# A change to a kernel

A Trainium2 kernel in raw Bass. Each change is traced through the code before it is run; then its result is given, and at the end why.

## The inputs

The reference program's inputs, by name, type and shape:

~~~text
L0_attn_x: float32 [4, 1024, 128]
L0_attn_Wq: float32 [128, 128]
L0_attn_bq: float32 [128]
L0_attn_Wk: float32 [128, 128]
L0_attn_bk: float32 [128]
L0_attn_Wv: float32 [128, 128]
L0_attn_bv: float32 [128]
L0_attn_Wo: float32 [128, 128]
L0_attn_bo: float32 [128]
L0_attn_rel_emb: float32 [32, 16]
L0_ffn_q_node_w: float32 [15, 128]
L0_ffn_q_node_b: float32 [15]
L0_ffn_q_w1: float32 [16, 128, 64]
L0_ffn_q_b1: float32 [16, 64]
L0_ffn_q_w2: float32 [16, 64, 128]
L0_ffn_q_b2: float32 [16, 128]
L0_ffn_k_node_w: float32 [15, 128]
L0_ffn_k_node_b: float32 [15]
L0_ffn_k_w1: float32 [16, 128, 64]
L0_ffn_k_b1: float32 [16, 64]
L0_ffn_k_w2: float32 [16, 64, 128]
L0_ffn_k_b2: float32 [16, 128]
L0_ffn_v_node_w: float32 [15, 128]
L0_ffn_v_node_b: float32 [15]
L0_ffn_v_w1: float32 [16, 128, 64]
L0_ffn_v_b1: float32 [16, 64]
L0_ffn_v_w2: float32 [16, 64, 128]
L0_ffn_v_b2: float32 [16, 128]
L1_attn_Wq: float32 [128, 128]
L1_attn_Wk: float32 [128, 128]
L1_attn_Wv: float32 [128, 128]
L1_ffn_W_r: float32 [128, 128]
L1_ffn_W_k: float32 [128, 128]
L1_ffn_W_v: float32 [128, 128]
L1_ffn_mu_r: float32 [128]
L1_ffn_mu_k: float32 [128]
~~~

## The kernel

This version passes the check below. Parts that the changes do not touch are left out, as marked.

~~~python
from contextlib import ExitStack
import concourse.bass as bass
from concourse import mybir
ALU = mybir.AluOpType
ACT = mybir.ActivationFunctionType
AXX = mybir.AxisListType.X
F32 = mybir.dt.float32
BF16 = mybir.dt.bfloat16
P = 128
B = 4
T = 1024
D = 128
# ... lines 13 to 15 left out
TPB = T // P
CH = 512
# ... lines 18 to 39 left out
class Mem:
# ... lines 41 to 44 left out
    def ps(self, name, shape, dt=F32):
        return self.ctx.enter_context(self.nc.psum_tensor(f"{self.tag}_{name}", shape, dt))
# ... lines 47 to 61 left out
def load_weights(nc, m, g, ins):
# ... lines 63 to 72 left out
    psW = m.ps("psW", [P, 8, D])
    psN = m.ps("psN", [P, 512])
    psE = m.ps("psE", [P, 512])
    psF = [m.ps(f"psF{i}", [P, CH]) for i in range(2)]
# ... lines 77 to 93 left out
    with nc.Block() as block:
# ... lines 95 to 114 left out
        def _(act):
            n = 0
            with nc.allow_non_contiguous_dma(reason="columns of biases, once"):
# ... lines 118 to 121 left out
                for f, nm in enumerate("qkv"):
                    act.dma_start(g["b1"][:, f, :], ins[f"L0_ffn_{nm}_b1"].rearrange("(m l) h -> (l h) m", l=2)).then_inc(loaded_misc, 16)
            act.dma_start(g["bv"][:, :], bcast("L0_attn_bv")).then_inc(loaded_misc, 16)
            act.dma_start(g["bo"][:, :], bcast("L0_attn_bo")).then_inc(loaded_misc, 16)
            for f, nm in enumerate("qkv"):
                act.dma_start(g["node_b"][:, f * NODES:(f + 1) * NODES], bcast(f"L0_ffn_{nm}_node_b")).then_inc(loaded_misc, 16)
                act.dma_start(g["w1"][:, f, :].rearrange("d (l h) -> d l h", l=LEAVES), ins[f"L0_ffn_{nm}_w1"].rearrange("l d h -> d l h")).then_inc(loaded_misc, 16)
                act.dma_start(g["w2"][:, f, :, :], ins[f"L0_ffn_{nm}_w2"].rearrange("(m l) h o -> (l h) m o", l=2)).then_inc(loaded_misc, 16)
            act.wait_ge(zeroed, 1)
            for f, nm in enumerate("qkv"):
                r = SELROW + f * LEAVES
                act.dma_start(b2f[r:r + LEAVES, f, :], ins[f"L0_ffn_{nm}_b2"]).then_inc(loaded_b2, 16)
            act.wait_ge(bias_ready, 1)
            act.activation(erow[:, :], psE[0:HEADS, 0:ERW], ACT.Exp, scale=HEAD_SCALE).then_inc(erow_ready, 1)
            act.wait_ge(transposed, 1)
            act.activation(g["w_a"][:, :, :], psW[:, 0:4, :], ACT.Copy).then_inc(copied, 1)
            act.activation(g["w_d"][:, :, :], psW[:, 4:7, :], ACT.Copy).then_inc(copied, 1)
            act.activation(g["node_wT"][:, :], psN[:, 0:FF * NODES], ACT.Copy).then_inc(copied, 1)
            act.wait_ge(copied, 3)
            for i in range(HEADS // 2):
                act.wait_ge(flipped, i + 1)
                act.activation(g["ebias"][:, 2 * i:2 * i + 2, :].rearrange("p h q -> p (h q)"), psF[i % 2][:, :], ACT.Copy).then_inc(flip_taken, 1)
# ... lines 144 to 146 left out
        def _(pool):
            st = Steps(pool, made)
            st.did(pool.memset(identf[:, :], 0.0))
            st.did(pool.memset(g["identb"][:, :], 0.0))
# ... lines 151 to 153 left out
            st.did(pool.memset(g["masknegT"][:, :], 0.0))
            st.did(pool.memset(g["leafx"][:, :], -NEG))
            st.settle()
            for t in (identf, g["identb"]):
# ... lines 158 to 165 left out
            st.did(pool.affine_select(out=g["masknegT"][:, :], in_=g["masknegT"][:, :], compare_op=ALU.is_ge, fill=NEG, base=0,
# ... lines 167 to 203 left out
def pipeline(eng, stages, count=NCH):
    most = max(lag for _, lag in stages)
    start = most + 2 + most % 2
    def step(n, u, static):
        for stage, lag in stages:
            if not static:
# ... lines 210 to 260 left out
def project_heads(nc, m, g, w, biased):
# ... lines 262 to 266 left out
    psT = [m.ps(f"psT{u}", [P, CH]) for u in range(2)]
    psQK = [m.ps(f"psQK{u}", [P, 2, CH]) for u in range(2)]
    psV = [m.ps(f"psV{u}", [P, TPC, D]) for u in range(2)]
# ... lines 270 to 275 left out
    with nc.Block() as block:
        @block.vector
        def _(dve):
# ... lines 279 to 281 left out
                norm.scale(dve, c, u, transposed, early)
            def values(c, u, early):
                dve.wait_ge(qkv_done, c + 1)
                v_all = g["v_all"][:, :, :, :].rearrange("p h (c t) e -> p h c t e", t=TPC)
                for t in range(TPC):
                    vout = v_all[:, :, c, t, :]
                    vin = psV[u][:, t, :].rearrange("p (h e) -> p h e", h=HEADS)
                    if biased:
                        last = dve.tensor_tensor(vout, vin, g["bv"][:, :].rearrange("p (h e) -> p h e", h=HEADS), ALU.add)
                    else:
                        last = dve.tensor_copy(vout, vin)
                last.then_inc(v_taken, 1)
            def lows(c, u, early):
                dve.wait_ge(mid_ready, c + 1)
                dve.tensor_tensor(parts[u][:, :, 2, :], rest[:, u], parts[u][:, :, 1, :], ALU.subtract).then_inc(lo_ready, 1)
            pipeline(dve, [(scale, 1), (statistics, 0), (values, 3), (lows, 4)])
        @block.gpsimd
        def _(pool):
            def rests(c, u, early):
                wait_alone(pool, hi_ready, c + 1, passed)
                pool.tensor_tensor(rest[:, u], qk[:, u], parts[u][:, :, 0, :], ALU.subtract).then_inc(rest_ready, 1)
            pipeline(pool, [(rests, 3)])
        @block.scalar
        def _(act):
            def root(c, u, early):
                norm.take_root(act, c, u)
            def turned(c, u, early):
                act.wait_ge(transposed, c + 1)
                if not early:
                    act.wait_ge(qkv_done, c - 1)
                act.activation(xnT[:, u, :], psT[u][:, :], ACT.Copy).then_inc(xnT_ready, 1)
            def highs(c, u, early):
                act.wait_ge(qkv_done, c + 1)
                if not early:
                    act.wait_ge(rest_ready, c - 1)
                for i in range(2):
                    if biased:
                        ins = act.activation(qk[:, u, i, :], psQK[u][:, i, :], ACT.Identity, bias=g["bias_qk"][:, i:i + 1])
                    else:
                        ins = act.activation(qk[:, u, i, :], psQK[u][:, i, :], ACT.Copy, scale=HEAD_SCALE if i == 0 else 1.0)
                ins.then_inc(qk_ready, 1)
                act.wait_ge(qk_ready, c + 1)
                if not early:
                    act.wait_ge(stored[u], (c - u) * (8 * STORES))
                act.activation(parts[u][:, :, 0, :], qk[:, u], ACT.Copy).then_inc(hi_ready, 1)
            def mids(c, u, early):
                act.wait_ge(rest_ready, c + 1)
                act.activation(parts[u][:, :, 1, :], rest[:, u], ACT.Copy).then_inc(mid_ready, 1)
            pipeline(act, [(turned, 1), (root, 0), (highs, 3), (mids, 4)])
        @block.tensor
        def _(pe):
            def turn(c, u, early):
                pe.wait_ge(norm.xn_ready, c + 1)
                if not early:
                    pe.wait_ge(xnT_ready, c - 1)
                for t in range(TPC):
                    last = pe.transpose(psT[u][:, t * P:(t + 1) * P], norm.xn[:, u, t, :], g["identf"][:, :])
                last.then_inc(transposed, 1)
            def project(c, u, early):
                pe.wait_ge(xnT_ready, c + 1)
                if not early:
                    pe.wait_ge(qk_ready, c - 1)
                    pe.wait_ge(v_taken, c - 1)
                for i in range(2):
                    pe.matmul(psQK[u][:, i, :], w[:, i, :], xnT[:, u, :], start=True, stop=True)
                for t in range(TPC):
                    last = pe.matmul(psV[u][:, t, :], xnT[:, u, t * P:(t + 1) * P], w[:, 2, :], start=True, stop=True)
                last.then_inc(qkv_done, 1)
            pipeline(pe, [(turn, 1), (project, 2)])
        @block.sync
        def _(sp):
            def store(part, ready):
                def run(c, u, early):
                    sp.wait_ge(ready, c + 1)
                    at = (c - u) * (HSZ // 2) + u * CH
                    q = bass.AP(g["q_dram"].tensor, at + part * HD * T, [[B * HSZ, HEADS], [T, HD], [1, CH]])
                    sp.dma_start(q, parts[u][:, 0, part, :]).then_inc(stored[u], 16)
                    k = bass.AP(g["k_dram"].tensor, at + part * T, [[B * HSZ, HEADS], [PARTS * T, HD], [1, CH]])
                    sp.dma_start(k, parts[u][:, 1, part, :]).then_inc(stored[u], 16)
                return run
# ... lines 362 to 376 stand in the diff
    def near(kb):
        return kb * P, min(T, kb * P + (NEAR if causal else P))
    def query_tile(k):
        return k if causal else TPB - 1 - k
    def place(qb):
        return 2 * qb if qb < TPB // 2 else 2 * (TPB - 1 - qb) + 1
    qS = [m.sb(f"qS{u}", [P, T], BF16) for u in range(B)]
    kS = [m.sb(f"kS{u}", [P, T], BF16) for u in range(B)]
    probs = [m.sb(f"probs{p}", [P, TPB, T]) for p in range(2)]
    masked = [m.sb(f"masked{p}", [P, TPB, P]) for p in range(2)] if not causal else None
    v_ones = [m.sb(f"v_ones{p}", [P, TPB, VW]) for p in range(2)]
    v_only = [m.sb(f"v_only{p}", [P, TPB, VW]) for p in range(2)] if not causal else None
    ones_only = m.sb("ones_only", [P, VW]) if not causal else None
    mx = m.sb("mx", [P, 2, TPB])
    NMP = 2 if causal else 3
    nm = m.sb("nm", [P, 2, NMP, TPB], BF16)
    mrow = [m.sb(f"mrow{p}", [NMP * TPB, P], BF16) for p in range(2)]
    if not causal:
        nm_rest = m.sb("nm_rest", [P, 2, TPB])
        unused = m.sb("unused", [P, 2, T])
# ... lines 397 to 405 stand in the diff
    o_stored = [m.sem(f"o_stored{p}") for p in range(2)]
    maxima_done = m.sem("maxima_done")
    max_taken = m.sem("max_taken")
    nm_hi, nm_ready = m.sem("nm_hi"), m.sem("nm_ready")
    later_done, later_kept = m.sem("later_done"), m.sem("later_kept")
    nm_steps = m.sem("nm_steps")
    rows_done, rows_taken = m.sem("rows_done"), m.sem("rows_taken")
    scores_done = m.sem("scores_done")
    exp_done = m.sem("exp_done")
    near_done = m.sem("near_done")
    v_staged, passed = m.sem("v_staged"), m.sem("passed")
    pv_done, o_taken = m.sem("pv_done"), m.sem("o_taken")
    def program(eng, step):
        for u in range(B):
            step(u, u, u)
        with eng.Fori(1, HEADS - 1) as h:
            for u in range(B):
                step(h * B + u, u, None)
        for u in range(B):
            step(NG - B + u, u, NG - B + u)
    with nc.Block() as block:
        @block.sync
        def _(sp):
            sp.wait_ge(cleared, 1)
            def load_s(n, u):
                q = bass.AP(g["q_dram"].tensor, n * HSZ, [[T, PARTS * HD], [0, PARTS], [1, T]])
                sp.dma_start(qS[u][0:SROWS, :], q).then_inc(s_loaded[u], 16)
                k = bass.AP(g["k_dram"].tensor, n * HSZ, [[0, PARTS], [T, HD * PARTS], [1, T]])
                sp.dma_start(kS[u][0:SROWS, :], k).then_inc(s_loaded[u], 16)
            def load_r(n, u):
                sp.wait_ge(rows_taken, n + 1)
                sp.dma_start(qS[u][MROW:MROW + NMP, :].rearrange("s (q w) -> s q w", w=P), mrow[u % 2][:, :]).then_inc(r_loaded[u], 16)
            for n in range(3):
                load_s(n, n)
            load_r(0, 0)
            def step(n, u, known):
                if known is None or known < NG - 3:
                    if known != 0:
                        sp.wait_ge(scores_done, n * UNITS)
                    load_s(n + 3, (u + 3) % B)
                if known is None or known < NG - 1:
                    load_r(n + 1, (u + 1) % B)
                if known != 0:
                    sp.wait_ge(o_taken, n)
                    sp.dma_start(store_at(n - 1), oT[(u + 1) % 2][:, :]).then_inc(o_stored[(u + 1) % 2], 16)
            def store_at(n):
                return bass.AP(g["o_dram"].tensor, n * (VW * T), [[2 * P, 4], [T, VW], [1, 2 * P]])
            program(sp, step)
            sp.wait_ge(o_taken, NG)
            sp.dma_start(store_at(NG - 1), oT[1][:, :]).then_inc(o_stored[1], 16)
            for p in range(2):
                sp.wait_ge(o_stored[p], 16 * NG // 2)
        @block.vector
        def _(dve):
            for u in range(B):
                dve.memset(qS[u][:, :].bitcast(F32), 0.0)
                last = dve.memset(kS[u][:, :], 1.0)
            last.then_inc(cleared, 1)
            def maxima(n, p, static):
                for k in range(TPB):
                    qb = query_tile(k)
                    dve.wait_ge(maxima_done, n * TPB + k + 1)
                    w = (qb + 1) * P if causal else T
                    if k == 0 and (static is None or static >= 2):
                        dve.wait_ge(nm_ready, n - 1)
                        if not causal:
                            dve.wait_ge(later_done, (n - 1) * TPB)
                    dve.tensor_reduce(mx[:, p, qb:qb + 1], psM[k % 2][:, 0:w], AXX, ALU.max, negate=not causal).then_inc(max_taken, 1)
                if not causal:
                    return
                dve.wait_ge(max_taken, (n + 1) * TPB)
                if static is None or static >= 2:
                    dve.wait_ge(rows_done, n - 1)
                dve.tensor_scalar(nm[:, p, 0, :], mx[:, p, :], -1.0, None, ALU.mult).then_inc(nm_hi, 1)
                dve.wait_ge(nm_hi, n + 1)
                dve.scalar_tensor_tensor(nm[:, p, 1, :], mx[:, p, :], -1.0, nm[:, p, 0, :], ALU.mult, ALU.subtract).then_inc(nm_ready, 1)
            for n in range(2):
                maxima(n, n, n)
            def step(n, u, known):
                if known is None or known < NG - 2:
                    maxima(n + 2, u % 2, None if known is None else known + 2)
            program(dve, step)
        @block.gpsimd
        def _(pool):
            for p in range(2):
                pool.memset(v_ones[p][:, :, :], 0.0)
                if not causal:
                    pool.memset(v_only[p][:, :, :], 0.0)
            if not causal:
                pool.memset(ones_only[:, :], 0.0)
            pool.memset(mrow[0][:, :], 0.0).then_inc(pool_ready, 1)
            pool.wait_ge(pool_ready, 1)
            if not causal:
                pool.memset(ones_only[:, HD:2 * HD], 1.0)
            pool.memset(v_ones[0][:, :, HD:2 * HD], 1.0)
            pool.memset(v_ones[1][:, :, HD:2 * HD], 1.0).then_inc(pool_ready, 1)
            def stage_v(n, p):
                src = g["v_all"][:, :, :, :].rearrange("p h (b t) e -> p (h b) t e", b=B)[:, n, :, :]
                ins = pool.tensor_copy(v_ones[p][:, :, 0:HD], src)
                if not causal:
                    ins = pool.tensor_copy(v_only[p][:, :, 0:HD], src)
                ins.then_inc(v_staged, 1)
            def minus_maxima(n, p, static):
                st = Steps(pool, nm_steps, n * 3)
                wait_alone(pool, max_taken, (n + 1) * TPB, passed)
                if static is None or static >= 2:
                    wait_alone(pool, rows_done, n - 1, passed)
                st.did(pool.tensor_copy(nm[:, p, 0, :], mx[:, p, :]))
                st.settle_alone(passed)
                st.did(pool.tensor_tensor(nm_rest[:, p, :], mx[:, p, :], nm[:, p, 0, :], ALU.subtract))
                st.settle_alone(passed)
                st.did(pool.tensor_copy(nm[:, p, 1, :], nm_rest[:, p, :]))
                st.settle_alone(passed)
                pool.tensor_tensor(nm[:, p, 2, :], nm_rest[:, p, :], nm[:, p, 1, :], ALU.subtract).then_inc(nm_ready, 1)
            def keep_later(n, p):
                pool.wait_ge(later_done, (n + 1) * TPB)
                pool.tensor_copy(g["later"][:, n, :], later[:, p, :]).then_inc(later_kept, 1)
            pool.wait_ge(pool_ready, 2)
            stage_v(0, 0)
            if not causal:
                minus_maxima(0, 0, 0)
                keep_later(0, 0)
            def step(n, u, known):
                p = u % 2
                more = known is None or known < NG - 1
                if not causal and more:
                    minus_maxima(n + 1, 1 - p, None if known is None else known + 1)
                for kb in range(TPB):
                    a, z = near(kb)
                    wait_alone(pool, exp_done, n * UNITS + first_unit[kb + 1], passed)
                    if causal:
                        pool.tensor_tensor(probs[p][:, kb, a:z], probs[p][:, kb, a:z], ebias_of(n, u, z - a), ALU.mult).then_inc(near_done, 1)
                    else:
                        if kb == 0 and (known is None or known >= 2):
                            pool.wait_ge(pv_done, n - 1)
                        pool.tensor_tensor(masked[p][:, kb, 0:z - a], probs[p][:, kb, a:z], g["tri"][:, 0:z - a], ALU.mult).then_inc(near_done, 1)
                    if kb == 1 and not causal and more:
                        keep_later(n + 1, 1 - p)
                    if kb == LAG and more:
                        if known != 0:
                            pool.wait_ge(pv_done, n)
                        stage_v(n + 1, 1 - p)
            def ebias_of(n, u, w):
                return g["ebias"][:, n // B if isinstance(n, int) else (n - u) // B, 0:w]
            program(pool, step)
        @block.scalar
        def _(act):
            def take_rows(n, u, static):
                p = u % 2
                act.wait_ge(rows_done, n + 1)
# ... lines 556 to 562 stand in the diff
                act.wait_ge(max_taken, n * TPB + k + 1)
                if static is None or static * TPB + k >= 2:
                    act.wait_ge(later_done, n * TPB + k - 1)
                if k == 0 and (static is None or static >= 2):
                    act.wait_ge(later_kept, n - 1)
                act.activation(unused[:, k % 2, 0:T - a], psM[k % 2][:, a:T], ACT.Exp, bias=mx[:, p, qb:qb + 1],
                               accum_out=later[:, p, place(qb):place(qb) + 1]).then_inc(later_done, 1)
            act.wait_ge(pool_ready, 1)
            if not causal:
                for k in range(TPB):
                    sum_later(0, k, 0, 0)
            take_rows(0, 0, 0)
            if not causal:
                for k in range(TPB - 1):
                    sum_later(1, k, 1, 1)
            def take_o(n, p, static):
                act.wait_ge(pv_done, n + 1)
# ... lines 580 to 600 stand in the diff
                        take_o(n - 1, 1 - p, None if known is None else known - 1)
            program(act, step)
            take_o(NG - 1, 1, NG - 1)
        @block.tensor
        def _(pe):
            def max_scores(n, u, k, static):
                qb = query_tile(k)
                if static is None or static > 0 or k >= 2:
                    pe.wait_ge(max_taken, n * TPB + k - 1)
                    if not causal:
                        pe.wait_ge(later_done, n * TPB + k - 1)
                if k == 0:
                    pe.wait_ge(s_loaded[u], (n - u + B) * (32 // B))
                w = (qb + 1) * P if causal else T
                for h in range(-(-w // CH)):
                    a, z = h * CH, min((h + 1) * CH, w)
                    holds_diagonal = causal and z == w
                    last = pe.matmul(psM[k % 2][:, a:z], qS[u][0:MROW, qb * P:(qb + 1) * P], kS[u][0:MROW, a:z], start=True, stop=not holds_diagonal)
                if causal:
                    last = pe.matmul(psM[k % 2][:, w - P:w], g["identb"][:, :], g["maskneg"][:, :], start=False, stop=True)
                last.then_inc(maxima_done, 1)
            def max_rows(n, p, static):
# ... lines 623 to 641 stand in the diff
                    pe.wait_ge(v_staged, n + 1)
                    if static is None or static > 0:
                        pe.wait_ge(o_taken, n)
                if causal:
                    pe.wait_ge(near_done, n * TPB + kb + 1)
                    for c in range(4):
                        out = psO[c * VW:(c + 1) * VW, 0:2 * P]
                        pr = probs[p][:, kb, :].rearrange("p (q w) -> p q w", w=P)
                        if kb <= c:
                            last = pe.matmul(out.rearrange("p (q w) -> p q w", w=P), v_ones[p][:, kb, :], pr[:, c:TPB - c:TPB - 1 - 2 * c, :],
                                             start=kb == 0, stop=False, tile_position=(0, c * VW))
                        elif kb <= TPB - 1 - c:
                            b = TPB - 1 - c
                            last = pe.matmul(out[:, P:2 * P], v_ones[p][:, kb, :], pr[:, b, :],
                                             start=False, stop=kb == TPB - 1 - c, tile_position=(0, c * VW))
                    if kb == TPB - 1:
                        last.then_inc(pv_done, 1)
                    return
                pe.wait_ge(exp_done, n * UNITS + first_unit[kb + 1])
                pr = probs[p][:, kb, :].rearrange("p (q w) -> p q w", w=P)
                for c in range(4):
                    out = psO[c * VW:(c + 1) * VW, 0:2 * P]
                    if kb == 0 and c == 0:
                        pe.matmul(out.rearrange("p (q w) -> p q w", w=P), ones_only[:, :], pr[:, 0:TPB:TPB - 1, :],
                                  start=True, stop=False, tile_position=(0, 0))
                        pe.matmul(out[:, P:2 * P], v_only[p][:, 0, :], pr[:, TPB - 1, :], start=False, stop=False, tile_position=(0, 0))
                    elif kb < c:
                        pe.matmul(out.rearrange("p (q w) -> p q w", w=P), v_ones[p][:, kb, :], pr[:, c:TPB - c:TPB - 1 - 2 * c, :],
                                  start=kb == 0, stop=False, tile_position=(0, c * VW))
                    elif kb < TPB - 1 - c:
                        pe.matmul(out[:, P:2 * P], v_ones[p][:, kb, :], pr[:, TPB - 1 - c, :], start=False, stop=False, tile_position=(0, c * VW))
                if kb < TPB - 1:
                    return
                for c in range(1, 4):
                    if c < SUM_DIAGONAL:
                        pe.matmul(psO[c * VW:(c + 1) * VW, 0:P], ones_only[:, :], probs[p][:, c, c * P:(c + 1) * P],
                                  start=False, stop=False, tile_position=(0, c * VW))
                pe.wait_ge(near_done, (n + 1) * TPB)
                for half in range(2):
                    for c in range(4):
                        qb = TPB - 1 - c if half else c
                        last = pe.matmul(psO[c * VW:(c + 1) * VW, half * P:(half + 1) * P], v_only[p][:, qb, :], masked[p][:, qb, :],
                                         start=False, stop=half == 1, tile_position=(0, c * VW))
                last.then_inc(pv_done, 1)
            pe.wait_ge(cleared, 1)
            for n in range(2):
                for qb in range(TPB):
                    max_scores(n, n, qb, n)
                if n == 0:
                    max_rows(0, 0, 0)
# ... lines 692 to 700 stand in the diff
                        values(n, p, kb - LAG, known)
                    elif known != 0:
                        values(n - 1, 1 - p, kb - LAG + TPB, None if known is None else known - 1)
            program(pe, step)
            for kb in range(TPB - LAG, TPB):
                values(NG - 1, 1, kb, NG - 1)
class Gather:
    def __init__(self, nc, m, g):
        self.g = g
        self.den = m.sb("den", [P, B * T * HEADS // P])
        self.rden = m.sb("rden", [P, B * T * HEADS // P])
        self.num = [m.sb(f"num{i}", [P, T]) for i in range(2)]
        self.inv = [m.sb(f"inv{i}", [P, T]) for i in range(2)]
        self.den_loaded, self.rden_ready, self.rden_stored = m.sem("den_loaded"), m.sem("rden_ready"), m.sem("rden_stored")
        self.loaded = [m.sem(f"heads_loaded{i}") for i in range(B)]
        self.att_ready = m.sem("att_ready")
    def reciprocals(self, dve):
        dve.wait_ge(self.den_loaded, 16)
        dve.reciprocal(self.rden[:, :], self.den[:, :]).then_inc(self.rden_ready, 1)
    def divide(self, pool, c, u, att):
        b = c // CPB
        num, inv = (t[b % 2][:, :].rearrange("p (c q w) -> p c q w", q=2, w=P) for t in (self.num, self.inv))
        for k in range(TPC):
            at = k if u == 0 else TPC - 1 - k
            last = pool.tensor_tensor(att[:, u, k, :], num[:, at, u, :], inv[:, at, u, :], ALU.mult)
        last.then_inc(self.att_ready, 1)
    def load(self, sp):
        g, o, r = self.g, self.g["o_dram"].tensor, self.g["r_dram"].tensor
        half = T // 2
        sp.dma_start(self.den[:, :], bass.AP(o, HD * T, [[VW * T, HEADS * B], [half, 2], [1, half]])).then_inc(self.den_loaded, 16)
        for b in range(2):
            self.load_num(sp, b)
        sp.wait_ge(self.rden_ready, 1)
        sp.dma_start(bass.AP(r, 0, [[half, P], [1, half]]), self.rden[:, :]).then_inc(self.rden_stored, 16)
        sp.wait_ge(self.rden_stored, 16)
        for b in range(B):
            if b >= 2:
                sp.wait_ge(self.att_ready, (b - 1) * CPB)
                self.load_num(sp, b)
            sp.dma_start(self.inv[b % 2][:, :], bass.AP(r, b * T, [[B * T, HEADS], [0, HD], [1, T]])).then_inc(self.loaded[b], 16)
    def load_num(self, sp, b):
        o = self.g["o_dram"].tensor
        sp.dma_start(self.num[b % 2][:, :], bass.AP(o, b * (VW * T), [[B * VW * T, HEADS], [T, HD], [1, T]])).then_inc(self.loaded[b], 16)
def add_projected(nc, m, g):
    norm, gather = Norm(m, g["x"]), Gather(nc, m, g)
    att = m.sb("att", [P, 2, TPC, P])
    xnT_now = m.sb("xnT_now", [P, 2, CH])
    NN = FF * NODES
    score = m.sb("score", [P, TPC, NN])
    bits = m.sb("bits", [P, TPC, NN])
    nbits = m.sb("nbits", [P, TPC, NN])
    way = [m.sb(f"way{i}", [P, TPC, FF, 2 ** (i + 1)]) for i in range(DEPTH - 1)]
    sel = m.sb("sel", [P, 2, TPC, P])
    psY = [m.ps(f"psY{u}", [P, TPC, D]) for u in range(2)]
    psT = [m.ps(f"psT{u}", [P, CH]) for u in range(2)]
    psN = [m.ps(f"psN{u}", [P, TPC, NN]) for u in range(2)]
    psL = m.ps("psL", [P, CH])
    projected, added, bias_added = m.sem("projected"), m.sem("added"), m.sem("bias_added")
    transposed, xnT_ready = m.sem("transposed"), m.sem("xnT_ready")
    noded, sel_ready, sel_turned, sel_taken = m.sem("noded"), m.sem("sel_ready"), m.sem("sel_turned"), m.sem("sel_taken")
    route_steps, cleared = m.sem("route_steps"), m.sem("cleared")
    ROUTE = 3 + DEPTH
    with nc.Block() as block:
        @block.sync
        def _(sp):
            gather.load(sp)
        @block.gpsimd
        def _(pool):
            def bias(c):
                xs = g["x"][:, c * TPC:(c + 1) * TPC, :]
                pool.tensor_tensor(xs, xs, g["bo"][:, :].unsqueeze(1).to_broadcast([P, TPC, D]), ALU.add).then_inc(bias_added, 1)
            def divide(c):
                b, u = c // CPB, c % CPB
                if u == 0:
                    pool.wait_ge(gather.loaded[b], 32)
                if c >= 2:
                    pool.wait_ge(projected, c - 1)
                gather.divide(pool, c, u, att)
            AHEAD = 4
            for c in range(AHEAD):
                bias(c)
            for c in range(NCH):
                divide(c)
                if c + AHEAD < NCH:
                    bias(c + AHEAD)
        @block.vector
        def _(dve):
# ... lines 788 to 798 left out
            def route(c, u, early):
# ... lines 800 to 824 left out
                assert st.n == ROUTE
# ... lines 826 to 828 left out
        def _(act):
            def root(c, u, early):
                norm.take_root(act, c, u)
            def turned(c, u, early):
# ... lines 833 to 835 left out
                act.activation(xnT_now[:, u, :], psT[u][:, :], ACT.Copy).then_inc(xnT_ready, 1)
                act.activation(g["xnT_all"][:, bass.ds(c * CH, CH)], psT[u][:, :], ACT.Copy).then_inc(xnT_ready, 1)
            def selected(c, u, early):
                act.wait_ge(sel_turned, c + 1)
                act.activation(g["selT"][:, bass.ds(c * CH, CH)], psL[:, :], ACT.Copy).then_inc(sel_taken, 1)
            pipeline(act, [(turned, 2), (root, 1), (selected, 4)])
        @block.tensor
        def _(pe):
# ... lines 844 to 864 left out
            def select(c, u, early):
                pe.wait_ge(sel_ready, c + 1)
                if not (early and isinstance(c, int) and c == 0):
# ... lines 868 to 872 left out
def trees(nc, m, g):
# ... lines 874 to 876 left out
    psH = [m.ps(f"psH{i}", [P, CH]) for i in range(2)]
    psO = [m.ps(f"psO{i}", [P, CH]) for i in range(2)]
    psV = m.ps("psV", [P, CH])
# ... lines 880 to 882 left out
    LAG = 2
    with nc.Block() as block:
# ... lines 885 to 893 left out
        def _(pe):
            def body(f, b, u, first):
                c = b * CPB + u + f * NCH
                toks = bass.ds(b * T + u * CH, CH)
                for i in range(HID + LAG):
# ... lines 899 to 905 left out
                    if i >= LAG:
                        j = i - LAG
                        pe.wait_ge(hid_ready, c * HID + j + 1)
                        if j == 0 and not (first or (isinstance(b, int) and b == 0 and f == 0)):
                            pe.wait_ge(out_taken, c - 1)
                        pe.matmul(psO[u][:, :], g["w2"][:, f, j, :], hid[j % NH][:, :], start=j == 0, stop=False).then_inc(used, 1)
                for part in range(PARTS):
                    last = pe.matmul(psO[u][:, :], g["b2p"][:, part, f, :], g["selT"][:, toks], start=False, stop=part == PARTS - 1)
# ... lines 914 to 933 left out
        def _(dve):
            dve.sem_inc(v_taken, 1)
            def body(f, b, u, first):
                c = b * CPB + u + f * NCH
                dve.wait_ge(out_done, c + 1)
                if f < FF - 1:
                    dve.tensor_copy(g["qkT"][:, f, bass.ds(b * T + u * CH, CH)], psO[u][:, :]).then_inc(out_taken, 1)
                else:
                    dve.tensor_copy(vT[:, :], psO[u][:, :]).then_inc(out_taken, 1)
# ... lines 943 to 945 left out
def attend_wide(nc, m, g):
    SC = float(D) ** -0.5
    qs = m.sb("qs", [P, T])
    probs = [m.sb(f"probs{i}", [P, T]) for i in range(2)]
    turned = [m.sb(f"turned{i}", [P, T]) for i in range(2)]
    mx, nmx, den, rden = m.sb("mx", [P, 2]), m.sb("nmx", [P, 2]), m.sb("den", [P, 2]), m.sb("rden", [P, 2])
    psS = [m.ps(f"psS{i}", [P, T]) for i in range(2)]
    psT = m.ps("psT", [P, 2, CH])
    psY = m.ps("psY", [P, CH])
    q_staged, scored, max_taken, shift_ready = m.sem("q_staged"), m.sem("scored"), m.sem("max_taken"), m.sem("shift_ready")
    exp_done, flipped, valued, added, rden_ready = (m.sem(n) for n in ("exp_done", "flipped", "valued", "added", "rden_ready"))
# ... lines 957 to 961 left out
    with nc.Block() as block:
        @block.tensor
        def _(pe):
            def score(b, qb, first):
# ... lines 966 to 968 left out
                if not first or qb >= 2:
                    pe.wait_ge(exp_done, n - 1)
                for h in range(2):
                    last = pe.matmul(psS[qb % 2][:, h * CH:(h + 1) * CH], qs[:, qb * P:(qb + 1) * P],
                                     g["qkT"][:, 1, bass.ds(b * T + h * CH, CH)], start=True, stop=True)
                last.then_inc(scored, 1)
            def turn(b, qb, first):
                n = b * TPB + qb
                pe.wait_ge(exp_done, n + 1)
                for h in range(2):
                    if not first or qb:
                        pe.wait_ge(flip_taken[h], n)
                    for k in range(4):
                        kb = 4 * h + k
                        last = pe.transpose(psT[:, h, k * P:(k + 1) * P], probs[qb % 2][:, kb * P:(kb + 1) * P], g["identf"][:, :])
# ... lines 984 to 1012 left out
        def _(dve):
            def body(b, first):
                def shift(qb):
# ... lines 1016 to 1018 left out
                    dve.tensor_reduce(mx[:, p:p + 1], psS[p][:, :], AXX, ALU.max).then_inc(max_taken, 1)
                    dve.wait_ge(max_taken, n + 1)
                    if not first or qb >= 2:
                        dve.wait_ge(exp_done, n - 1)
# ... lines 1023 to 1046 left out
        def _(act):
            def body(b, first):
                def exponentials(qb):
# ... lines 1050 to 1055 left out
                    act.activation(probs[p][:, :], psS[p][:, :], ACT.Exp, bias=nmx[:, p:p + 1], scale=SC,
                                   accum_out=den[:, p:p + 1]).then_inc(exp_done, 1)
                exponentials(0)
                for qb in range(TPB):
# ... lines 1060 to 1063 left out
                    act.activation(turned[qb % 2][:, 0:CH], psT[:, 0, :], ACT.Copy).then_inc(flip_taken[0], 1)
# ... lines 1065 to 1067 left out
def finish_layers(nc, m, g, out):
# ... lines 1069 to 1080 left out
    psA = m.ps("psA", [P, TPC, D])
    psT = [m.ps(f"psT{u}", [P, CH]) for u in range(2)]
    psK = m.ps("psK", [P, CH])
    psR = [m.ps(f"psR{u}", [P, CH]) for u in range(2)]
    psV = [m.ps(f"psV{u}", [P, CH]) for u in range(2)]
# ... lines 1086 to 1090 left out
    with nc.Block() as block:
# ... lines 1092 to 1174 left out
        def _(act):
            def root(c, u, early):
                norm.take_root(act, c, u)
            def turned(c, u, early):
# ... lines 1179 to 1182 left out
                act.activation(xT[u][:, 1:1 + CH], psT[u][:, :], ACT.Copy).then_inc(xT_ready, 1)
            def earlier(c, u, early):
# ... lines 1185 to 1187 left out
                for i in range(2):
                    last = act.activation(prev[:, u, i, :], xT[u][:, 0:CH], ACT.Copy, scale=omm[:, i:i + 1])
                last.then_inc(prev_ready, 1)
            def gates(c, u, early):
# ... lines 1192 to 1198 left out
                act.activation(gate[:, u, :], psR[u][:, :], ACT.Sigmoid).then_inc(gate_ready, 1)
            pipeline(act, [(earlier, 3), (gates, 4), (turned, 2), (root, 1)])
        @block.tensor
        def _(pe):
# ... lines 1203 to 1206 left out
            def untransposed(c, u, early):
                pe.wait_ge(gather.att_ready, c + 1)
                if not (isinstance(c, int) and c == 0):
# ... lines 1210 to 1220 left out
            def keys(c, u, early):
                pe.wait_ge(mix_ready, c + 1)
                if not (isinstance(c, int) and c == 0):
# ... lines 1224 to 1227 left out
                for t in range(TPC):
                    last = pe.matmul(psR[u][:, t * P:(t + 1) * P], mix[:, u, 0, t * P:(t + 1) * P], g["w_d"][:, 0, :], start=True, stop=True)
# ... lines 1230 to 1238 left out
def build(nc, ins, out, phases=99):
    ctx = ExitStack()
    with ctx:
        gm = Mem(nc, ctx, "g")
        g = {
            "x": gm.sb("x", [P, NT, D]),
            "identf": gm.sb("identf", [P, P]), "identb": gm.sb("identb", [P, P], BF16),
# ... lines 1246 to 1250 left out
            "masknegT": gm.sb("masknegT", [P, P], BF16),
# ... lines 1252 to 1319 left out
~~~

## The check

Each version is built for the chip and then run in the instruction-level simulator with its race detector on. The run must end, and the outputs must be finite and agree with the reference within bounds. A version can fail by a data race, a semaphore race, a deadlock, NaN or inf, wrong values, a read of memory that it has not written, or a refusal by the build. The simulator fills memory that was never written with NaN and refuses most reads of bytes that still belong to an earlier tile.

## Change 1, to the kernel above

~~~diff
--- before.py
+++ after.py
@@ -362,15 +362,17 @@
             pipeline(sp, [(store(0, hi_ready), 0), (store(1, mid_ready), 1), (store(2, lo_ready), 1)])
             for u in range(2):
                 sp.wait_ge(stored[u], 16 * STORES * NCH // 2)
+PEO, ACO = 0, 0
 def attend_heads(nc, m, g, causal):
     SUM_DIAGONAL = TPB // 2
-    ROWS_AT = 1 if causal else 3
     NG = HEADS * B
     LAG = 3
+    ROWS_AT = LAG
     halves = [[h for h in range(2) if (h + 1) * CH > kb * P] for kb in range(TPB)]
     first_unit = [sum(len(x) for x in halves[:kb]) for kb in range(TPB + 1)]
     UNITS = first_unit[-1]
-    assert UNITS % 2 == 0
+    NS = 3
+    assert UNITS % NS == 0
     def columns(kb, h):
         lo = max(h * CH, kb * P)
         return lo, (h + 1) * CH
@@ -397,9 +399,9 @@
         later = m.sb("later", [P, 2, TPB])
     oT = [m.sb(f"oT{p}", [P, 2 * P]) for p in range(2)]
     psM = [m.ps(f"psM{i}", [P, T]) for i in range(2)]
-    psS = [m.ps(f"psS{i}", [P, CH]) for i in range(2)]
+    psS = [m.ps(f"psS{i}", [P, CH]) for i in range(NS)]
     psO = m.ps("psO", [P, CH])
-    psR = m.ps("psR", [P, CH])
+    psR = psO[:, 2 * P:3 * P]
     cleared, pool_ready = m.sem("cleared"), m.sem("pool_ready")
     s_loaded = [m.sem(f"s_loaded{u}") for u in range(B)]
     r_loaded = [m.sem(f"r_loaded{u}") for u in range(B)]
@@ -556,7 +558,7 @@
                 if static is None or static >= 2:
                     m2 = (u + 2) % B
                     act.wait_ge(r_loaded[m2], (n - 2 - m2 + B) * (16 // B))
-                act.activation(mrow[p][:, :], psR[0:NMP * TPB, 0:P], ACT.Copy).then_inc(rows_taken, 1)
+                act.activation(mrow[p][:, :], psR[0:NMP * TPB, :], ACT.Copy).then_inc(rows_taken, 1)
             def sum_later(n, k, p, static):
                 qb = query_tile(k)
                 a = qb * P if qb >= SUM_DIAGONAL else (qb + 1) * P
@@ -580,21 +582,27 @@
                 if static is None or static >= 2:
                     act.wait_ge(o_stored[p], (n - p) * 8)
                 act.activation(oT[p][:, :], psO[:, 0:2 * P], ACT.Copy).then_inc(o_taken, 1)
+            def later_part(n, p, kb, known):
+                if kb == 0 and (known is None or known < NG - 1):
+                    sum_later(n + 1, TPB - 1, 1 - p, None if known is None else known + 1)
+                if kb >= 1 and (known is None or known < NG - 2):
+                    sum_later(n + 2, kb - 1, p, None if known is None else known + 2)
             def step(n, u, known):
                 p = u % 2
                 for kb in range(TPB):
-                    if not causal:
-                        if kb == 0 and (known is None or known < NG - 1):
-                            sum_later(n + 1, TPB - 1, 1 - p, None if known is None else known + 1)
-                        if kb >= 1 and (known is None or known < NG - 2):
-                            sum_later(n + 2, kb - 1, p, None if known is None else known + 2)
+                    if not causal and ACO == 0:
+                        later_part(n, p, kb, known)
                     for i, h in enumerate(halves[kb]):
                         a, z = columns(kb, h)
                         unit = first_unit[kb] + i
                         act.wait_ge(scores_done, n * UNITS + unit + 1)
                         if kb == 0 and i == 0 and (known is None or known >= 2):
                             act.wait_ge(pv_done, n - 1)
-                        act.activation(probs[p][:, kb, a:z], psS[unit % 2][:, a - h * CH:z - h * CH], ACT.Exp).then_inc(exp_done, 1)
+                        act.activation(probs[p][:, kb, a:z], psS[unit % NS][:, a - h * CH:z - h * CH], ACT.Exp).then_inc(exp_done, 1)
+                        if ACO == 1 and i == 0 and not causal:
+                            later_part(n, p, kb, known)
+                    if ACO == 2 and not causal:
+                        later_part(n, p, kb, known)
                     if kb == ROWS_AT and (known is None or known < NG - 1):
                         take_rows(n + 1, (u + 1) % B, None if known is None else known + 1)
                     if kb == 2 and known != 0:
@@ -623,19 +631,19 @@
                 pe.wait_ge(nm_ready, n + 1)
                 if static is None or static > 0:
                     pe.wait_ge(rows_taken, n)
-                pe.matmul(psR[0:NMP * TPB, 0:P], nm[:, p, :, :].rearrange("p s q -> p (s q)"), g["identb"][:, :], start=True, stop=True).then_inc(rows_done, 1)
+                pe.matmul(psR[0:NMP * TPB, :], nm[:, p, :, :].rearrange("p s q -> p (s q)"), g["identb"][:, :], start=True, stop=True).then_inc(rows_done, 1)
             def scores(n, u, kb, static):
                 if kb == 0:
                     pe.wait_ge(r_loaded[u], (n - u + B) * (16 // B))
                 for i, h in enumerate(halves[kb]):
                     a, z = columns(kb, h)
                     unit = first_unit[kb] + i
-                    if static is None or static > 0 or unit >= 2:
-                        pe.wait_ge(exp_done, n * UNITS + unit - 1)
+                    if static is None or static > 0 or unit >= NS:
+                        pe.wait_ge(exp_done, n * UNITS + unit + 1 - NS)
                     masks = causal and i == 0
-                    last = pe.matmul(psS[unit % 2][:, a - h * CH:z - h * CH], kS[u][:, kb * P:(kb + 1) * P], qS[u][:, a:z], start=True, stop=not masks)
+                    last = pe.matmul(psS[unit % NS][:, a - h * CH:z - h * CH], kS[u][:, kb * P:(kb + 1) * P], qS[u][:, a:z], start=True, stop=not masks)
                     if masks:
-                        last = pe.matmul(psS[unit % 2][:, a - h * CH:a - h * CH + P], g["identb"][:, :], g["masknegT"][:, :], start=False, stop=True)
+                        last = pe.matmul(psS[unit % NS][:, a - h * CH:a - h * CH + P], g["identb"][:, :], g["masknegT"][:, :], start=False, stop=True)
                     last.then_inc(scores_done, 1)
             def values(n, p, kb, static):
                 if kb == 0:
@@ -692,9 +700,10 @@
             def step(n, u, known):
                 p = u % 2
                 for kb in range(TPB):
-                    scores(n, u, kb, known)
+                    if PEO == 0 or causal: scores(n, u, kb, known)
                     if known is None or known < NG - 2:
                         max_scores(n + 2, (u + 2) % B, kb, None)
+                    if PEO == 1 and not causal: scores(n, u, kb, known)
                     if kb == ROWS_AT and (known is None or known < NG - 1):
                         max_rows(n + 1, 1 - p, None)
                     if kb >= LAG:
~~~

### Trace

1. Hunks in order.
 - `PEO, ACO = 0, 0` are new; `ROWS_AT` goes from 1 (causal) or 3 to `LAG` = 3; `NS = 3`, with an assert on `UNITS % NS`.
 - `psS` grows from 2 to 3 tensors of one bank; `psR` changes from its own bank to `psO[:, 2 * P:3 * P]`.
 - `take_rows` reads `psR[0:NMP * TPB, :]` into `mrow[p]`.
 - The ACT step moves `sum_later` into `later_part` and indexes `psS[unit % NS]`.
 - `max_rows` writes `psR[0:NMP * TPB, :]`; `scores` uses `unit % NS` and waits `exp_done` at `unit + 1 - NS`.
 - The PE step guards `scores` with `PEO`.

2. Constants. `halves[kb]` has two entries for kb 0..3 and one for kb 4..7. `first_unit` is 0,2,4,6,8,9,10,11,12, so `UNITS` = 12 and 12 % 3 = 0. `unit % NS` stays in rotation across steps, since 12n is a multiple of 3.

3. PSUM space. `psM`: 2 tensors of 1024 fp32, 2 banks each, 4 banks. `psS`: 3 banks. `psO`: 1 bank. The total is 8 of 8, and `psR` takes none. It fits.

4. Are the three score slots reused safely? Unit 3 of n=0 writes slot 0 and waits `exp_done` >= 3+1-3 = 1, which is exp of unit 0. Unit 0 of n=1 writes slot 0 and waits 12+0+1-3 = 10, the exp of unit 9, whose slot is 0. Unit 7 of step n waits 12n+5, the exp of unit 4, slot 1. The last unit, 11 of n=NG-1, waits 12n+9, the exp of unit 8, slot 2. Units 0..2 of n=0 write fresh slots. ACT alone increments `exp_done`. Closed by `pe.wait_ge(exp_done, n * UNITS + unit + 1 - NS)`.

5. `ACO` is 0, so `later_part` runs before the exps, where the old block stood, with identical arguments. `PEO` is 0, so `scores` keeps its place. Neither changes any order.

6. Does the later `ROWS_AT` deadlock the causal version? ACT step n, kb 3: exps of units 6 and 7, then `take_rows(n+1)` waits `rows_done` n+2. PE at kb 3 issues `scores` (needs `exp_done` 12n+5), `max_scores(n+2, 3)` (needs `max_taken` 8(n+2)+2), then `max_rows(n+1)` (needs `nm_ready` n+2 and `rows_taken` n+1). DVE's `maxima(n+2)` waits `rows_done` n+1, given in PE step n-1. SP's `load_r(n+1)` follows `rows_taken` n+2, and PE asks for that `r_loaded` only in step n+1. `take_o(n-1)` needs `o_stored` for n-3, which SP queues in step n-2. No cycle closes among these. In the other version `max_scores(n+2, 3)` also needs `later_done` 8(n+2)+2, which ACT gives before unit 4 at kb 2. That is satisfiable too.

7. Does the `start=True` of `max_rows` destroy a partial sum in `psO`? The Trainium skill's PSUM page says a first matmul clears the written bits of the whole bank on each quadrant it touches, but not data. `psR[0:16]` or `psR[0:24]` touches quadrant 0, in the bank of the c=0 group. In step n, kb 0, 1 and 2 run `values(n-1, ...)` for 5, 6 and 7; the group n-1 ends at kb 2. At kb 3 `max_rows(n+1)` precedes `values(n, p, 0)`, whose first matmul has `start` true. So the clear falls between two groups. `values(n, p, 0)` clearing the bits in turn leaves the data in columns 256:384. The values matmuls write columns 0:256 only. Numbers and bytes are intact.

8. The bank itself: who else touches it while PE writes `psR`? ACT's `take_o(n-1)` reads `psO[:, 0:2 * P]`, all partitions, at its kb 2 after units 4 and 5. Its increment is `o_taken`, reaching n. On PE, the wait for `o_taken` n stands in `values` at kb 0, which follows `max_rows(n+1)` in the kb 3 iteration. In the kb 3 iteration, the waits before `max_rows(n+1)` finishes its own are:
 - `exp_done` 12n+5 (unit 4), which ACT gives before unit 5 and before `take_o`;
 - `max_taken` 8(n+2)+2, from DVE, which in `maxima` waits on nothing incremented after `take_o(n-1)`;
 - `later_done` 8(n+2)+2 in the other version, before unit 4;
 - `nm_ready` n+2, computed from the maxima of n+1, which PE finished scoring in step n-1;
 - `rows_taken` n+1, from ACT step n-1.
 None is past `take_o(n-1)`. Take n=1: PE needs `exp_done` 17, `nm_ready` 3, `rows_taken` 2, while `take_o(0)` comes after `exp_done` 18. Thus the write to partitions 0..15 or 0..23, columns 256:384, is unordered with the read of the same bank and quadrant. The Trainium skill's PSUM page says a TensorE write and a ScalarE read in one bank and quadrant collide even at disjoint columns, and that the hardware does not arbitrate.

9. The reverse pair: ACT reads `psR` while PE writes `psO`. After `.then_inc(rows_done, 1)` PE goes straight into `values(n, p, 0)`. Its waits are `v_staged` n+1, `o_taken` n and, for n=1, `exp_done` 14 (or `near_done` 9 in the causal version). None is `rows_taken` n+2. Its matmul for c=0 writes partitions 0..31, columns 0:256. ACT reaches `take_rows(n+1)` only after units 6 and 7, released by `rows_done`. For n=1, PE may run `values(1, 1, 0)` with `exp_done` at 18, and in kb 4 `scores` needs `exp_done` 18, again before `take_rows`; `values(1, 1, 1)` then follows. The read of `psR[0:NMP * TPB, :]` is ordered after `max_rows` and before the next `max_rows` through `rows_taken`, but with no values matmul of the same step's early kb. Formerly `psR` was a separate bank, so neither pair shared anything. This second pair recurs each step with a next row, in both versions of `causal`.

10. Does the quadrant rescue it? `psR` begins at partition 0, and `take_o` reads all 128 partitions, so quadrant 0 is common in step 8. In step 9 the c=0 output also begins at partition 0. Neither separates.

11. Operands. `psR[0:NMP * TPB, :]` is 16 or 24 partitions by 128 fp32, the same shape as before and inside one bank. `mrow[p]` has `[NMP * TPB, P]`, which matches. `take_rows` reads only bytes written by `max_rows`, waited through `rows_done` n+1. No unwritten read appears.

12. Weighing. Slot rotation, space, operand shapes, written bits and progress hold. The fault is the shared bank: `max_rows(n+1)` against `take_o(n-1)`, and early `values` matmuls of step n, such as `values(n, p, 0)` or `values(n, p, 1)`, against `take_rows(n+1)`. The missing order is certain on paper; actual overlap in time depends on the schedule, though the second pair is likely because both sides are released by the same matmul. The bytes are disjoint, so a detector that compared only bytes would let it through. With bank conflicts counted, the forecast is a data race in the form of a PSUM bank conflict.

Verdict before the run: it fails with a data race (chance of passing: 27 in 100).

### Result

The version failed with a data race.

~~~text
PsumBankConflict: PSUM bank conflict (core 0): Activation READ(heads1_psO) and the earlier PE WRITE(heads1_psO) both use PSUM bank 7, partitions 0-31, and nothing orders them: the earlier instruction is PE instruction #169 and engine Activation is only synchronized with PE instructions through #159.
Prior Instruction I-2468 :  PE Matmult wait:S[heads1_near_done]>=2 out=[dt.float32@heads1_psO_set+128:[[512, 32], [1, 128]]] in=[dt.float32@heads1_probs0_set+1920:[[8192, 128], [1, 128]], dt.float32@heads1_v_ones0_set+32:[[256, 128], [1, 32]]] start_tensor_calc=False stop_tensor_calc=False tile_size=(128, 32) tile_position=(0, 0) 
Current Instruction I-1875 : ACT Activation wait:S[heads1_rows_done]>=2 out=[dt.bfloat16@heads1_mrow1_set:[[128, 16], [1, 128]]] in=[dt.float32@heads1_psO_set+256:[[512, 16], [1, 128]], 0, 1, 0] func=ActivationFunctionType.Copy  update:S[heads1_rows_taken]++1
~~~

## Trying a fix

Step 9 found this pair. The read into `mrow1` after `rows_done` >= 2 is `take_rows(1)`; the write after `near_done` >= 2, columns 128:256 of `psO`, is `values(0, 0, 1)`. A repair that leaves `psR` in the shared bank must order this pair and step 8's pair.

~~~diff
--- before.py
+++ after.py
@@ -706,5 +706,8 @@
                     if PEO == 1 and not causal: scores(n, u, kb, known)
                     if kb == ROWS_AT and (known is None or known < NG - 1):
+                        if known != 0:
+                            pe.wait_ge(o_taken, n)
                         max_rows(n + 1, 1 - p, None)
+                        pe.wait_ge(rows_taken, n + 2)
                     if kb >= LAG:
                         values(n, p, kb - LAG, known)
~~~

PE now enters the shared bank for `max_rows(n + 1)` only after `take_o(n - 1)`, and starts `values(n, p, 0)` only after `take_rows(n + 1)`. The new risk is deadlock, but ACT needs only units through 7, `pv_done` n and `rows_done` n + 2, all issued before the respective waits. The last step skips both, so `rows_taken` is never asked beyond NG. A hidden fault in left-out lines is the main doubt. Chance of passing: 86 in 100.

The patched version passed the check.

The run confirms both orders together and that the new waits close no deadlock; it tests neither wait alone, and the patched version was not run on a chip. It cures the fault, keeping three score slots and the shared bank, but gives up the overlaps of `max_rows` with `take_o` and of `values` with `take_rows`. "ACT needs only" omits waits: `take_o` also waits `o_stored[p]`, `sum_later` waits `max_taken`, `later_done` and `later_kept`, and `take_rows` waits `r_loaded[m2]`.

## Why change 1 failed

The deciding rule is in the message and in the Trainium skill's PSUM page: a TensorE write and a ScalarE read in one bank and quadrant need an order between them even at disjoint columns, since they collide when they overlap in time. In the passing kernel the line `psR = m.ps("psR", [P, CH])` gave the rows their own bank. A chip would be harmed whenever the two overlap in time; this kernel was not run there.

The trace in hindsight. Step 9 decided it: its worked case was n=1, and the message shows the same pair one step earlier, at n=0. Step 8's pair needs `take_o(n-1)`, so it cannot occur at n=0; its counts (17 against 18) recount correctly, but no run reported it or tested its wait alone. The first result settles step 12's open doubt: for this pair of instructions on different engines in one PSUM bank, the detector compares bank and partitions, not bytes.

To carry over. When a PSUM tensor is folded into the spare columns of another's bank, list every reader and writer of both. For each pair on different engines that shares a quadrant of the bank, find an order made by one wait or a chain of them, since disjoint columns do not keep such a pair from colliding when it overlaps in time.
